# Decoder layer with self-attention, latent cross-attention and a top-two expert feed-forward

A Trainium2 kernel in raw Bass, and a series of changes to it. Each change is traced through the code, then its result is given.

The kernel keeps the activations in SBUF as `x3` and runs three phases over them: self-attention in 256-row blocks, cross-attention against a compressed context, and an eight-expert feed-forward with top-two routing, the last two in four blocks of 512 rows. `Program` collects steps per engine queue; each compute step raises its engine's counter and each DMA its channel's, and a step's `after` names turn into waits on the counts that were last recorded under those names. Inside `pr.loop`, a name not yet set in the body becomes a `Carried` wait on the value from before the loop or from the previous trip. Many matmul inputs are split into high and low `F32R` parts and multiplied in three products that accumulate in one PSUM bank; ScalarE and VectorE evacuate the banks. `pr.barrier()` separates the phases, whose SBUF buffers overlay each other through `Space` offsets.

## The inputs

The reference program's inputs, by name, type and shape:

~~~text
x: float32 [32, 64, 256]
ctx_512: float32 [32, 64, 64]
L0_attn_ln_q_g: float32 [256]
L0_attn_ln_q_b: float32 [256]
L0_attn_Wq: float32 [256, 256]
L0_attn_bq: float32 [256]
L0_attn_ln_kv_g: float32 [256]
L0_attn_ln_kv_b: float32 [256]
L0_attn_Wkv: float32 [256, 512]
L0_attn_bkv: float32 [512]
L0_attn_ln_h_g: float32 [16]
L0_attn_ln_h_b: float32 [16]
L0_attn_Wo: float32 [256, 256]
L0_attn_bo: float32 [256]
L0_xattn_Wq: float32 [2048, 256]
L0_xattn_w_kc_q: float32 [16, 128, 192]
L0_xattn_w_kc_kv: float32 [16, 128, 64]
L0_xattn_W_qr: float32 [16, 192, 64]
L0_xattn_W_kr: float32 [16, 64, 64]
L0_xattn_Wo: float32 [256, 2048]
L0_ffn_Wr: float32 [256, 8]
L0_ffn_Wg: float32 [8, 256, 256]
L0_ffn_Wu: float32 [8, 256, 256]
L0_ffn_Wd: float32 [8, 256, 256]
~~~

## The kernel

This version passes the check below. Parts that the changes do not touch are left out, as marked.

~~~python
from contextlib import ExitStack, contextmanager
import numpy as np
import concourse.bass as bass
from concourse import mybir
F32 = mybir.dt.float32
F32R = mybir.dt.float32r
I32 = mybir.dt.int32
ALU = mybir.AluOpType
ACT = mybir.ActivationFunctionType
AX = mybir.AxisListType.X
EPS = 1e-5
B, S, D = 32, 64, 256
P = 128
NT = B * S // P
KD = D // P
H, HD = 16, 16
NP = H // 2
VW = 2 * HD + 2
XH, XK, XC, XQ = 16, 128, 64, 192
HQ = XQ // 2
E, F = 8, 256
KF = F // P
def constants():
# ... lines 24 to 33 left out
    def angles(pos, dim):
        inv = (np.float32(1.0) / np.float32(10000.0) ** (np.arange(0, dim, 2, dtype=np.float32) / np.float32(dim))).astype(np.float32)
        return (pos.astype(np.float32)[:, None] * inv[None, :]).astype(np.float32).astype(np.float64)
# ... lines 37 to 53 left out
    c["before"] = np.tile((i[None, :] < i[:, None]).astype(np.float64).reshape(1, -1), (P, 1))
    c["power"] = np.tile(np.array([[-0.5, -0.5, 0.5, 0.5] + [-0.5] * 32]), (P, 1))
    return {k: np.ascontiguousarray(v, dtype=np.float32) for k, v in c.items()}
class Counter:
    def __init__(self, sem, step):
        self.sem, self.step, self.counts = sem, step, [0]
    def count_up(self, k):
        self.counts += [0] * (k + 1 - len(self.counts))
        self.counts[k] += 1
        return Done(self, k, self.counts[k])
class Done:
    def __init__(self, counter, k, n):
        self.counter, self.k, self.n = counter, k, n
class Carried:
    def __init__(self, name, k, first):
        self.name, self.k, self.first = name, k, first
class Program:
    def __init__(self, nc, ctx):
# ... lines 72 to 74 left out
        self.counters = {e: Counter(self.semaphore("done_" + e), 1) for e in self.queues if e != "sync"}
# ... lines 76 to 79 left out
    def semaphore(self, name):
        return self.ctx.enter_context(self.nc.semaphore(name))
    @property
    def k(self):
        return len(self.trips) - 1
    def segment(self, trips):
        self.trips.append(trips)
        for q in self.queues.values():
            q.append([])
    @contextmanager
    def loop(self, trips):
        self.segment(trips)
        self.inside = set()
        yield
        self.finals[self.k] = dict(self.last)
        self.segment(1)
    def ref(self, name):
        if self.trips[-1] > 1 and name not in self.inside:
            return Carried(name, self.k, self.last.get(name))
        return self.last.get(name)
    def do(self, engine, fn, after=(), name=None):
        done = self.counters[engine].count_up(self.k)
        self.add(engine, fn, after, self.counters[engine])
        return self.named(name, done)
    def dma(self, channel, fn, after=(), name=None, engine="sync"):
        if channel not in self.channels:
            self.channels[channel] = Counter(self.semaphore("dma_" + channel), 16)
# ... lines 107 to 109 left out
    def named(self, name, done):
        if name:
            self.last[name] = done
            if self.trips[-1] > 1:
                self.inside.add(name)
        return done
    def add(self, engine, fn, after, counter):
        after = [self.ref(a) if isinstance(a, str) else a for a in after] + self.gate.pop(engine, [])
        self.queues[engine][-1].append((fn, [a for a in after if a], counter))
    def barrier(self):
        ends = [Done(c, self.k, 0) for c in list(self.counters.values()) + list(self.channels.values())]
        for d in ends:
            d.n = d.counter.counts[self.k] if self.k < len(d.counter.counts) else 0
        self.gate = {e: list(ends) for e in self.queues}
    def base(self, c, k):
        return sum(n * t for n, t in zip(c.counts[:k], self.trips[:k]))
    def count(self, c, k):
        return c.counts[k] if k < len(c.counts) else 0
    def value(self, d, k):
        if isinstance(d, Carried):
# ... lines 130 to 133 left out
            c, per = end.counter, self.count(end.counter, k)
            assert self.base(c, k) >= 1, "a wait for a register's value needs to be positive"
            const = max(self.base(c, k) - per + end.n, 1)
            if first and first[0][0] is c:
# ... lines 138 to 143 left out
    def emit(self):
        with self.nc.Block() as block:
            for engine, segments in self.queues.items():
                def body(e, segments=segments):
                    known = {}
                    for k, steps in enumerate(segments):
# ... lines 150 to 152 left out
                        if self.trips[k] == 1:
                            self.run(e, steps, waits, None, known)
                            continue
                        for w in waits:
# ... lines 157 to 179 left out
    def __init__(self, nc, start):
        self.nc, self.at = nc, start
# ... lines 182 to 186 left out
def decoder(nc, a, const_dram, const_at, out, phases=3):
    ctx = ExitStack()
    with ctx:
        pr = Program(nc, ctx)
        T = lambda fn, after=(), name=None: pr.do("tensor", fn, after, name)
        V = lambda fn, after=(), name=None: pr.do("vector", fn, after, name)
        A = lambda fn, after=(), name=None: pr.do("scalar", fn, after, name)
        G = lambda fn, after=(), name=None: pr.do("gpsimd", fn, after, name)
        ctx.enter_context(nc.allow_non_contiguous_dma(reason="small parameter vectors"))
        bank = [ctx.enter_context(nc.psum_tensor(f"bank{i}", [P, 512], F32)) for i in range(8)]
# ... lines 197 to 199 left out
        C = lambda name: cst[:, const_at[name][0]:const_at[name][1]]
# ... lines 201 to 216 left out
        ex = [keep(f"ex{i}", [P, 512]) for i in range(2)]
        xhat = keep("xhat", [P, 4, D])
        xth = keep("xth", [P, KD, 512], F32R)
        xtl = keep("xtl", [P, KD, 512], F32R)
        ident = C("ident")
        s1 = Space(nc, keep.at)
        yr = [Space(nc, s1.at)("yr0", [P, 2, 512])]
        w1 = s1("w1", [P, KD, 3 * D])
        w1h, w1l = s1("w1h", [P, KD, 3 * D], F32R), s1("w1l", [P, KD, 3 * D], F32R)
        wo1 = s1("wo1", [P, KD, D])
        lncol = s1("lncol", [P, 4, KD])
        hcol = s1("hcol", [P, 2])
        kcol = s1("kcol", [P, 2, 2])
        bwide = s1("bwide", [P, 2, KD, P])
        brow = s1("brow", [P, 4 * D])
        crow = s1("crow", [P, 3 * D])
        cvT = s1("cvT", [P, KD, P])
        borow = s1("borow", [P, D])
        crh, crl = s1("crh", [P, 512], F32R), s1("crl", [P, 512], F32R)
        onesr = s1("onesr", [P, P], F32R)
        qkb = s1("qkb", [P, 2, 512])
        prod = [s1(f"prod{i}", [P, 512]) for i in range(4)]
        yr.append(s1("yr1", [P, 2, 512]))
        sq = s1("sq", [P, 2, 512])
        hsum = s1("hsum", [P, 64])
        hvar = s1("hvar", [P, 64])
        half_v = s1("half_v", [P, 64])
        newton = s1("newton", [P, 64])
        hstd = s1("hstd", [P, 64])
        qT = [s1(f"qT{i}", [P, 2, 256]) for i in range(2)]
        kbd = [s1(f"kbd{i}", [P, 2, 4, P]) for i in range(2)]
        vbd = [s1(f"vbd{i}", [P, 4, NP * VW]) for i in range(2)]
        rden = s1("rden", [P, 2, 16])
        an = s1("an", [P, 2, D])
        aT = s1("aT", [P, KD, 256])
        w2 = Space(nc, keep.at)
        wbh = w2("wbh", [P, KD, 2, XH * HQ], F32R)
        wbl = w2("wbl", [P, KD, 2, XH * HQ], F32R)
        wqk = w2("wqk", [P, 4, 2, 2, 2, P])
        wop = w2("wop", [P, NP, D])
        third = max(s1.at, w2.at)
        s2 = Space(nc, third)
        wq_s = s2("wq_s", [P, XH, D])
        wkc_s = s2("wkc_s", [P, XH, XQ])
        wqr_s = s2("wqr_s", [HQ, XH, 2, XC])
        wkr_s = s2("wkr_s", [XC, XH, XC])
        wkv_s = s2("wkv_s", [P, XH, XC])
        wo_s = s2("wo_s", [P, 2, XH * XK])
        woT = Space(nc, third)("woT", [P, XH, D])
        wqrT = s2("wqrT", [XC, 8, 4 * HQ])
        wkrT = s2("wkrT", [XC, XH, XC])
# ... lines 268 to 279 left out
        s3 = Space(nc, keep.at)
        wgh, wgl = s3("wgh", [P, E, KD, F], F32R), s3("wgl", [P, E, KD, F], F32R)
        wuh, wul = s3("wuh", [P, E, KD, F], F32R), s3("wul", [P, E, KD, F], F32R)
        assert s3.at <= w2.at - 4 * NP * D
        s4 = Space(nc, w2.at)
        wr, wrh, wrl = s4("wr", [P, KD, E]), s4("wrh", [P, KD, E], F32R), s4("wrl", [P, KD, E], F32R)
        ew = s4("ew", [P, 4, E])
        emax = s4("emax", [P, 4])
        esum = s4("esum", [P, 4])
        rank = s4("rank", [P, 4, E])
        cmpa, cmpb = s4("cmpa", [P, 4, E, E]), s4("cmpb", [P, 4, E, E])
        assert s4.at <= third
        sg = [s4(f"sg{i}", [P, 512]) for i in range(2)]
        gu = [s4(f"gu{i}", [P, 512]) for i in range(2)]
        hhh = [s4(f"hhh{i}", [P, KF, 512], F32R) for i in range(2)]
        hhl = [s4(f"hhl{i}", [P, KF, 512], F32R) for i in range(2)]
        s5 = Space(nc, max(s4.at, rotated_at))
        raw = [s5(f"raw{i}", [P, 3, KD, F]) for i in range(3)]
        assert s5.at <= queries_at
        wdh, wdl = s5("wdh", [P, E, KF, D], F32R), s5("wdl", [P, E, KF, D], F32R)
        def mm(e, o, l, r, start, stop):
            return e.matmul(o, l, r, start=start, stop=stop, skip_group_check=True)
        def mm3(e, o, lh, ll, rh, rl, start, stop):
            mm(e, o, lh, rh, start, False)
            mm(e, o, lh, rl, False, False)
            return mm(e, o, ll, rh, False, stop)
        def tiles(first, n):
            def at(i):
# ... lines 308 to 370 left out
        def value_bias_T(e, i):
            for k in range(KD):
                last = e.transpose(bank[2][:, k * P:(k + 1) * P], crow[:, 2 * D + k * P:2 * D + (k + 1) * P], ident)
            return last
        t = T(value_bias_T, [t, dcst])
        t = A(lambda e, i: e.activation(cvT[:, :, :], bank[2][:, 0:2 * P].rearrange("p (k c) -> p k c", k=KD), ACT.Copy), [t])
        def out_bias(e, i):
            for k in range(KD):
                last = mm(e, bank[3][:, 0:D], cvT[:, k, :], wo1[:, k, :], k == 0, k == KD - 1)
            return last
# ... lines 381 to 399 left out
            def scale():
                for t in range(n):
                    V(lambda e, i, t=t: e.tensor_scalar(xhat[:, t, :], xs(t)(i), mv[:, t, 0:1], rstd[:, t:t + 1],
                                                        ALU.subtract, ALU.mult), ["rstd", "xhatT"], "xhat")
# ... lines 404 to 409 left out
        def normed_T(c):
            at = slice(256 * c, 256 * c + 256)
            yield from idle(1)
            def xhat_T(e, i):
                for k in range(KD):
                    for t in range(2):
                        last = e.transpose(bank[0][:, k * 256 + t * P:k * 256 + (t + 1) * P], xhat[:, t, k * P:(k + 1) * P], ident)
                return last
            T(xhat_T, ["xhat", "bank0", dcst], "xhatT")
            src = bank[0][:, :].rearrange("p (k n) -> p k n", k=KD)
            A(lambda e, i: e.activation(xth[:, :, at], src, ACT.Copy), ["xhatT", f"proj{c}"], "xth")
            V(lambda e, i: e.tensor_tensor(xtl[:, :, at], src, xth[:, :, at].bitcast(F32), ALU.subtract), ["xth", f"proj{c}"], "bank0")
            pr.named(f"xt{c}", pr.last["bank0"])
            V(lambda e, i: e.tensor_copy(hrow[c][:, 0:2], top[:, 2:4]), ["hrow_read"])
            V(lambda e, i: e.tensor_scalar(hrow[c][:, 2:4], rstd[:, 2:4], 4.0, None, ALU.mult), ["rstd", "hrow_read"], f"hrow{c}")
            pr.named("hstd", pr.last[f"hrow{c}"])
        cols = lambda c, t: slice(256 * c + t * P, 256 * c + (t + 1) * P)
        def project_rotate(c):
            yield from idle(5)
            for t in range(2):
                def qk(e, i, t=t):
                    o = bank[1 + t]
                    mm(e, o[:, :], onesr[0:1, :], crh[0:1, :], True, False)
                    mm(e, o[:, :], onesr[0:1, :], crl[0:1, :], False, False)
                    for k in range(KD):
                        last = mm3(e, o[:, :], xth[:, k, cols(c, t)], xtl[:, k, cols(c, t)],
                                   w1h[:, k, 0:512], w1l[:, k, 0:512], False, k == KD - 1)
                    return last
                T(qk, [f"xt{c}", f"bank{1 + t}", "w1l", "crow_split"], "qk")
                A(lambda e, i, t=t: e.activation(qkb[:, t, :], bank[1 + t][:, :], ACT.Copy), ["qk", "rot_g", "rot_v"], f"bank{1 + t}")
                pr.named("qkb", pr.last[f"bank{1 + t}"])
                yield from idle(2 - t)
            pair = qkb[:, :, :].rearrange("p t (h f two) -> p (t h) f two", f=8, two=2)
            ev, od = pair[:, :, :, 0], pair[:, :, :, 1]
            yp = yr[c][:, :, :].rearrange("p t (h f two) -> p (t h) f two", f=8, two=2)
            cc = C("rotc").rearrange("p (o f) -> p o f", o=1).broadcast_to([P, 64, 8])
            ss = C("rots").rearrange("p (o f) -> p o f", o=1).broadcast_to([P, 64, 8])
            pv = [q[:, :].rearrange("p (h f) -> p h f", f=8) for q in prod]
            G(lambda e, i: e.tensor_tensor(pv[2], ev, ss, ALU.mult), ["qkb", "rot_g"], "p2")
            V(lambda e, i: e.tensor_tensor(pv[3], od, cc, ALU.mult), ["qkb", "rot_g"], "p3")
            G(lambda e, i: e.tensor_tensor(yp[:, :, :, 1], pv[2], pv[3], ALU.add), ["p2", "p3", f"ynT{c}"], "rot_g")
            V(lambda e, i: e.tensor_tensor(pv[0], ev, cc, ALU.mult), ["qkb", "rot_v"], "p0")
            yield
            V(lambda e, i: e.tensor_tensor(pv[1], od, ss, ALU.mult), ["qkb", "rot_v"], "p1")
            V(lambda e, i: e.tensor_tensor(yp[:, :, :, 0], pv[0], pv[1], ALU.subtract), ["p0", "p1", f"ynT{c}"], "rot_v")
        def head_norm(c):
            def vv(e, i):
                for t in range(2):
                    for k in range(KD):
                        last = mm3(e, bank[1][:, t * D:(t + 1) * D], xth[:, k, cols(c, t)], xtl[:, k, cols(c, t)],
                                   w1h[:, k, 512:768], w1l[:, k, 512:768], k == 0, k == KD - 1)
                return last
            y3 = yr[c][:, :, :].rearrange("p t (h d) -> p (t h) d", d=HD)
# ... lines 463 to 500 left out
                def yn_T(e, i, t=t):
                    for n in range(4):
                        last = e.transpose(bank[0][:, n * P:(n + 1) * P], yr[c][:, t, n * P:(n + 1) * P], ident)
                    return last
# ... lines 505 to 517 left out
            def step_copy():
                A(lambda e, i: e.activation(ssb[p2][:, :], bank[s][:, :], ACT.Copy), [f"S{s}", f"ssbT{p2}"], f"ssb{p2}")
            def step_T():
                def go(e, i):
                    for n in range(4):
                        last = e.transpose(bank[tb][:, n * P:(n + 1) * P], ssb[p2][:, n * P:(n + 1) * P], ident)
                    return last
# ... lines 525 to 529 left out
            def step_maxT():
                T(lambda e, i: e.transpose(mrow, mhl[:, :].bitcast(F32), ident), ["mlow", "maxT"] + list(free), "maxTT")
                V(lambda e, i: e.tensor_copy(maxT[:, :], mrow), ["maxTT", "shift"], "maxT")
            def step_shift():
                def go(e, i):
                    for n in range(4):
                        last = mm(e, bank[s][:, n * P:(n + 1) * P], sel[:, n, :], maxT[:, :], False, n == 3)
                    return last
# ... lines 538 to 551 left out
        def attention(c):
            def scores(j):
                def go(e, i):
                    for tt in range(2):
                        for b in range(4):
                            r = slice(32 * j, 32 * j + 32)
                            last = mm(e, bank[3 + j % 2][:, (tt * 4 + b) * 64:(tt * 4 + b + 1) * 64],
                                      kbd[c][r, tt, b, :], qT[c][r, tt, b * 64:(b + 1) * 64],
                                      tt == 0 and b == 0, tt == 1 and b == 3)
                    return last
                T(go, [f"keys{c}", f"ex{j % 2}"], f"S{3 + j % 2}")
                pr.named(f"scores{c}", pr.last[f"S{3 + j % 2}"])
            steps = [softmax_steps(j, 3 + j % 2, 0.25, 5, bank[6][0:16, NP * VW:NP * VW + P]) for j in range(4)]
            yield
            scores(0)
            steps[0][0]()
            yield
            for j in range(4):
                steps[j][1]()
                if j:
                    weighted_values(j - 1, c)
                if j < 3:
                    scores(j + 1)
                    steps[j + 1][0]()
                steps[j][2]()
                yield
                steps[j][3]()
                yield
        def attention_out(blk, c):
# ... lines 581 to 597 left out
            def an_T(e, i):
                for k in range(KD):
                    for t in range(2):
                        last = e.transpose(bank[0][:, k * 256 + t * P:k * 256 + (t + 1) * P], an[:, t, k * P:(k + 1) * P], ident)
                return last
            T(an_T, ["an", "bank0"], "anT")
# ... lines 604 to 606 left out
            def proj_out(e, i):
                for t in range(2):
                    for k in range(KD):
                        last = mm(e, bank[2][:, t * 256:(t + 1) * 256], aT[:, k, t * P:(t + 1) * P], wo1[:, k, :], k == 0, k == KD - 1)
                return last
            T(proj_out, ["aT", "bank2"], "attn_out")
            yield
            V(lambda e, i: e.tensor_tensor(two(i), bank[2][:, :], two(i), ALU.add), ["attn_out", "xb"], "bank2")
        def interleave(*parts):
            parts = list(parts)
            while parts:
                for g in list(parts):
                    try:
                        next(g)
                    except StopIteration:
                        parts.remove(g)
        def idle(n):
            for _ in range(n):
                yield
        def period(b, of=None):
            of = of or (lambda n: lambda i: n)
            has = lambda n: 0 <= n < NT // 2
            parts = [attention(b % 2)] if has(b) else []
            if has(b - 1):
                parts.append(attention_out(of(b - 1), (b - 1) % 2))
            if has(b + 1):
                parts.append(head_norm((b + 1) % 2))
            if has(b + 2):
                parts.append(normed_T((b + 2) % 2))
                parts.append(project_rotate((b + 2) % 2))
            if has(b + 3):
                parts.append(normed(of(b + 3), (b + 3) % 2))
            interleave(*parts)
        for b in range(-3, 1):
            period(b)
        with pr.loop(2):
            for b in (1, 2):
                period(b, lambda n: lambda i: 2 * i + n)
        for b in range(5, 9):
            period(b)
        pr.barrier()
        def expert_load(n, after=()):
            for w, name in enumerate(["L0_ffn_Wg", "L0_ffn_Wu", "L0_ffn_Wd"]):
                pr.dma(f"raw{n % 3}", lambda e, i, w=w, name=name: e.dma_start(
                    raw[n % 3][:, w, :, :], a[name][n].rearrange("(k p) f -> p k f", p=P)), list(after) + [f"split{n % 3}", f"wd{n - 3}"])
# ... lines 652 to 659 left out
        if phases >= 2:
            bi = [0]
            def fold(mms, evacs):
                n = bi[0] % 8
                bi[0] += 1
                t = T(lambda e, i: mms(e, bank[n]), [f"fb{n}", dst[-1]])
                for eng, f in evacs(bank[n]):
                    t = (A if eng == "A" else V)(f, [t])
                pr.named(f"fb{n}", t)
                return t
            G(lambda e, i: e.memset(wqk[:, :, :, :, :, :], 0.0), name="wqk0")
            for hp in range(NP):
                for k in range(KD):
                    def mms(e, o, hp=hp, k=k):
                        for g in range(2):
                            last = mm(e, o[:, g * XQ:(g + 1) * XQ], wq_s[:, 2 * hp + g, k * P:(k + 1) * P], wkc_s[:, 2 * hp + g, :], True, True)
                        return last
# ... lines 677 to 682 left out
            for g8 in range(8):
                def mms(e, o, g8=g8):
                    for h in range(4):
                        last = e.transpose(o[0:XC, h * HQ:(h + 1) * HQ], wqr_s[:, (g8 // 2) * 4 + h, g8 % 2, :], ident[0:HQ, 0:HQ])
                    return last
                fold(mms, lambda o, g8=g8: [("A", lambda e, i: e.activation(wqrT[:, g8, :], o[0:XC, 0:4 * HQ], ACT.Copy))])
            for g in range(2):
                def mms(e, o, g=g):
                    for h in range(8):
                        last = e.transpose(o[0:XC, h * 64:(h + 1) * 64], wkr_s[:, 8 * g + h, :], ident[0:XC, 0:XC])
                    return last
                t = fold(mms, lambda o, g=g: [("A", lambda e, i: e.activation(
                    wkrT[:, 8 * g:8 * g + 8, :], o[0:XC, :].rearrange("p (h d) -> p h d", d=XC), ACT.Copy))])
            rows = {(0, 0): [(0, 96)], (1, 0): [(96, 128)], (1, 1): [(0, 64)], (2, 1): [(64, 128)],
                    (2, 2): [(0, 32)], (3, 2): [(32, 64), (64, 128)]}
            for (h, j), spans in rows.items():
                def mms(e, o, h=h, j=j):
                    for g8 in range(8):
                        last = mm(e, o[:, g8 * 64:(g8 + 1) * 64], wqrT[:, g8, j * P:(j + 1) * P], wkrT[:, (g8 // 2) * 4 + h, :], True, True)
                    return last
                def evacs(o, h=h, j=j, spans=spans):
                    pair, kt = h // 2, j - h // 2
                    res = []
                    for lo, hi in spans:
                        res.append(("A", lambda e, i, lo=lo, hi=hi: e.activation(
                            wqk[lo:hi, :, pair, :, kt, 64 * (h % 2):64 * (h % 2) + 64],
                            o[lo:hi, :].rearrange("p (g t d) -> p g t d", g=4, t=2), ACT.Copy)))
                    return res
                pr.gate.setdefault("tensor", []).append(t)
                pr.gate.setdefault("scalar", []).append(pr.last["wqk0"])
                fold(mms, evacs)
            for g in range(8):
                def mms(e, o, g=g):
                    for h in range(2):
                        for t in range(2):
                            last = e.transpose(o[:, (h * 2 + t) * P:(h * 2 + t + 1) * P], wo_s[:, t, (2 * g + h) * P:(2 * g + h + 1) * P], ident)
                    return last
                pr.gate.setdefault("vector", []).append(folded)
                t = fold(mms, lambda o, g=g: [("V", lambda e, i: e.tensor_copy(
                    woT[:, 2 * g:2 * g + 2, :], o[:, :].rearrange("p (h n) -> p h n", h=2)))])
            for g in range(4):
                def mms(e, o, g=g):
                    for q in range(2):
                        for h2 in range(2):
                            h = 4 * g + 2 * q + h2
                            last = mm(e, o[64 * h2:64 * h2 + 64, q * D:(q + 1) * D], wkv_s[:, h, :], woT[:, h, :], True, True)
                    return last
                pr.gate.setdefault("tensor", []).append(t)
                fold(mms, lambda o, g=g: [("A", lambda e, i: e.activation(
                    wop[:, 2 * g:2 * g + 2, :], o[:, :].rearrange("p (q n) -> p q n", q=2), ACT.Copy))])
            pr.barrier()
            cv = a["ctx_512"].rearrange("b l d -> l b d")
            def context_load(blk):
                for h in range(2):
                    def go(e, i, h=h):
                        f = blk(i)
                        src = cv[:, f * 8:f * 8 + 8, :] if isinstance(f, int) else cv[:, bass.ds(f * 8, 8), :]
                        return e.dma_start(ctxs[64 * h:64 * h + 64, :, :], src)
                    pr.dma("ctx", go, ["kvt"])
            def context(blk):
                bc = lambda n, lo, hi: C(n)[:, lo:hi].rearrange("p (o d) -> p o d", o=1).broadcast_to([P, 8, hi - lo])
                hc = XC // 2
                G(lambda e, i: e.tensor_tensor(kvr[:, :, :], ctxs[:, :, :], bc("kvc", 0, XC), ALU.mult), ["ctx", "kvbd", "kvt"], "kv_c")
                G(lambda e, i: e.tensor_tensor(kvt[:, :, 0:hc], ctxs[:, :, hc:XC], bc("kvs", 0, hc), ALU.mult), ["kvr"])
                G(lambda e, i: e.tensor_tensor(kvt[:, :, hc:XC], ctxs[:, :, 0:hc], bc("kvs", hc, XC), ALU.mult), ["kvr"], "kvt")
                G(lambda e, i: e.tensor_tensor(kvr[:, :, :], kvr[:, :, :], kvt[:, :, :], ALU.add), ["kv_c", "kvt"], "kvr")
            def context_diag():
                for h2 in range(2):
                    G(lambda e, i, h2=h2: e.tensor_tensor(
                        kvbd[:, :, 64 * h2:64 * h2 + 64], kvr[:, :, :],
                        C("half")[:, h2:h2 + 1].rearrange("p (o d) -> p o d", o=1).broadcast_to([P, 8, XC]), ALU.mult),
                        ["kvr", "ctxv", "kvbdT_ps"], "kvbd")
            def context_diag_T():
# ... lines 756 to 760 left out
                for n in range(2):
                    A(lambda e, i, n=n: e.activation(kvbdT[:, 4 * n:4 * n + 4, :], bank[6 + n][:, :].rearrange("p (b c) -> p b c", c=P), ACT.Copy),
                      ["kvbdT_ps", "S2", "S3"], "kvbdT")
            def norm_vectors(blk, after):
                layer_norm("cross", lambda t: tiles(lambda i: 4 * blk(i) + t, 1), 4, False, after)()
            def norm_T(k, half):
                at, o = slice(256 * half, 256 * half + 256), bank[7][:, 256:512]
                def go(e, i):
                    for t in range(2):
                        last = e.transpose(o[:, t * P:(t + 1) * P], xhat[:, 2 * half + t, k * P:(k + 1) * P], ident)
                    return last
                T(go, ["xhat", "xtl", "x_cross", "kvbdT", "maxT"], "xhatT")
                A(lambda e, i: e.activation(xth[:, k, at], o, ACT.Copy), ["xhatT", "proj"], "xth")
                V(lambda e, i: e.tensor_tensor(xtl[:, k, at], o, xth[:, k, at].bitcast(F32), ALU.subtract), ["xth", "proj"], "xtl")
            def queries(beside):
                def half_products(g, j):
                    n = (3 * g + j) % 2
                    for half in range(2):
                        def go(e, i, half=half):
                            for k in range(KD):
                                lo = (4 * HQ * g) + P * j
# ... lines 782 to 839 left out
                def spread_a(b):
                    T(lambda e, i: e.transpose(bank[4][0:16, 0:P], ihl[:, :].bitcast(F32), ident), ["ilow", "invT"], "invTT")
                    V(lambda e, i: e.tensor_copy(invT[:, :], bank[4][0:16, 0:P]), ["invTT", "spread"], "invT")
# ... lines 843 to 883 left out
            def cross_out(blk, t):
                one = tiles(lambda i: 4 * blk(i) + t, 1)
                for part in range(2):
                    mine = range(part * NP // 2, (part + 1) * NP // 2)
                    def go(e, i, mine=mine):
                        for n in mine:
                            last = mm(e, bank[7][:, 256:512], qc[:, n, t * P:(t + 1) * P], wop[:, n, :], n == mine[0], n == mine[-1])
                        return last
                    T(go, [f"cn{(2 * t + 1) % 2}", "x_cross", "xtl", "maxT"], "cross_out")
                    V(lambda e, i: e.tensor_tensor(one(i), bank[7][:, 256:512], one(i), ALU.add), ["cross_out"], "x_cross")
                    if not part:
                        yield
            def beside_attention(blk):
                for k, half in ((0, 0), (0, 1), (1, 0), (1, 1)):
                    norm_T(k, half)
                    yield
                for t in range(3):
                    yield from cross_out(blk, t)
                    yield
            def experts_ahead():
                pr.dma("wr", lambda e, i: e.dma_start(wr[:, :, :], a["L0_ffn_Wr"].rearrange("(k p) n -> p k n", p=P)))
                for n in range(3):
                    expert_load(n, ["proj", "lat", "rope0", "rope1"])
                yield from idle(2)
                for n in range(3):
                    for w in range(2):
                        expert_split(n, w, ["lat"])
                        yield
                V(lambda e, i: e.tensor_copy(wrh[:, :, :], wr[:, :, :]), ["wr"], "wrh")
                V(lambda e, i: e.tensor_tensor(wrl[:, :, :], wr[:, :, :], wrh[:, :, :].bitcast(F32), ALU.subtract), ["wrh"], "wrl")
            def ahead(blk):
                context_load(blk)
                yield
                context(blk)
            def block2(blk, nxt):
                def beside(n):
                    if n == 2:
                        context_diag()
                    if n == 9:
                        context_diag_T()
                    if n == 5:
                        norm_vectors(nxt or (lambda i: 0), [])
                queries(beside)
                interleave(cross_attention(), beside_attention(blk), ahead(nxt) if nxt else experts_ahead())
                interleave(cross_out(blk, 3))
            interleave(ahead(lambda i: 0))
            norm_vectors(lambda i: 0, [])
            for k, half in ((0, 0), (0, 1), (1, 0), (1, 1)):
                norm_T(k, half)
            with pr.loop(3):
                block2(lambda i: i, lambda i: i + 1)
            block2(lambda i: 3, None)
            pr.barrier()
        if phases >= 3:
            def norm3(blk):
                return layer_norm("ffn", lambda t: tiles(lambda i: 4 * blk(i) + t, 1), 4, False, [])
            def norm3_T():
                for k in range(KD):
                    def go(e, i, k=k):
                        for t in range(4):
                            last = e.transpose(bank[6 + k][:, t * P:(t + 1) * P], xhat[:, t, k * P:(k + 1) * P], ident)
                        return last
                    T(go, ["xhat", "xtl", "elog"], f"xhatT{k}")
                pr.named("xhatT", pr.last["xhatT1"])
            def high3():
                for k in range(KD):
                    A(lambda e, i, k=k: e.activation(xth[:, k, :], bank[6 + k][:, :], ACT.Copy), [f"xhatT{k}", "proj"], f"xth{k}")
                pr.named("xth", pr.last["xth1"])
            def low3():
                for k in range(KD):
                    V(lambda e, i, k=k: e.tensor_tensor(xtl[:, k, :], bank[6 + k][:, :], xth[:, k, :].bitcast(F32), ALU.subtract), [f"xth{k}", "proj"], "xtl")
            bc = lambda v: v[:, :].rearrange("p (t o) -> p t o", o=1).broadcast_to([P, 4, E])
            def route():
                def logits(e, i):
                    for t in range(4):
                        for k in range(KD):
                            last = mm3(e, bank[6][:, t * E:(t + 1) * E], xth[:, k, t * P:(t + 1) * P], xtl[:, k, t * P:(t + 1) * P],
                                       wrh[:, k, :], wrl[:, k, :], k == 0, k == KD - 1)
                    return last
                T(logits, ["xtl", "wrl"], "logits")
                l3 = bank[6][:, 0:4 * E].rearrange("p (t n) -> p t n", n=E)
                V(lambda e, i: e.tensor_reduce(emax[:, :], l3, AX, ALU.max), ["logits", "ffn_acc"], "emax")
                V(lambda e, i: e.tensor_tensor(ew[:, :, :], l3, bc(emax), ALU.subtract), ["emax", "ffn_acc"], "elog")
                A(lambda e, i: e.activation(ew[:, :, :], ew[:, :, :], ACT.Exp), ["elog"], "eexp")
            def route_top():
                mine = ew[:, :, :].rearrange("p t (i o) -> p t i o", o=1).broadcast_to([P, 4, E, E])
                other = ew[:, :, :].rearrange("p t (o j) -> p t o j", o=1).broadcast_to([P, 4, E, E])
                before = C("before").rearrange("p (o i j) -> p o i j", o=1, j=E).broadcast_to([P, 4, E, E])
                V(lambda e, i: e.tensor_tensor(cmpa[:, :, :, :], other, mine, ALU.is_gt), ["eexp"], "cmpa")
                V(lambda e, i: e.tensor_tensor(cmpb[:, :, :, :], other, mine, ALU.is_equal), ["eexp"], "cmpb")
                V(lambda e, i: e.tensor_tensor(cmpb[:, :, :, :], cmpb[:, :, :, :], before, ALU.mult), ["cmpb"], "cmpb")
                V(lambda e, i: e.tensor_tensor(cmpa[:, :, :, :], cmpa[:, :, :, :], cmpb[:, :, :, :], ALU.add), ["cmpa", "cmpb"], "cmpa")
                V(lambda e, i: e.tensor_reduce(rank[:, :, :], cmpa[:, :, :, :], AX, ALU.add), ["cmpa"], "rank")
                V(lambda e, i: e.scalar_tensor_tensor(ew[:, :, :], rank[:, :, :], 2.0, ew[:, :, :], ALU.is_lt, ALU.mult), ["rank"], "top_two")
                V(lambda e, i: e.tensor_reduce(esum[:, :], ew[:, :, :], AX, ALU.add), ["top_two"], "esum")
                V(lambda e, i: e.reciprocal(esum[:, :], esum[:, :]), ["esum"], "esum")
                V(lambda e, i: e.tensor_tensor(ew[:, :, :], ew[:, :, :], bc(esum), ALU.mult), ["esum"], "ew")
            def gate_up(n):
                p2 = n % 2
                for f in range(KF):
                    for w, (hi, lo) in enumerate(((wgh, wgl), (wuh, wul))):
                        def go(e, i, f=f, w=w, hi=hi, lo=lo):
                            for k in range(KD):
                                last = mm3(e, bank[2 * w + f][:, :], hi[:, n, k, f * P:(f + 1) * P], lo[:, n, k, f * P:(f + 1) * P],
                                           xth[:, k, :], xtl[:, k, :], k == 0, k == KD - 1)
                            return last
                        T(go, ["xth", "xtl", f"gu{f}", f"we{n}"], "proj")
                        pr.named(f"gu_ps{w}", pr.last["proj"])
                    A(lambda e, i, f=f: e.activation(sg[f][:, :], bank[f][:, :], ACT.Silu), ["gu_ps0", f"gu{f}"], f"silu{f}")
                    V(lambda e, i, f=f: e.tensor_tensor(gu[f][:, :], bank[2 + f][:, :], sg[f][:, :], ALU.mult),
                      ["gu_ps1", f"silu{f}", f"hlow{f}"], f"gu{f}")
                    A(lambda e, i, f=f: e.activation(hhh[p2][:, f, :], gu[f][:, :], ACT.Copy), [f"gu{f}", f"down{p2}"], f"hhigh{f}")
                    (V if f else G)(lambda e, i, f=f: e.tensor_tensor(hhl[p2][:, f, :], gu[f][:, :], hhh[p2][:, f, :].bitcast(F32), ALU.subtract),
                      [f"hhigh{f}"], f"hlow{f}")
                    pr.named(f"hh{p2}_{f}", pr.last[f"hlow{f}"])
            def down(n, blk):
                p2 = n % 2
                for half in range(2):
                    def go(e, i, half=half):
                        for t in range(2):
                            for k in range(KF):
                                tt = 2 * half + t
                                at = slice(tt * P, (tt + 1) * P)
                                last = mm3(e, bank[4 + half][:, t * D:(t + 1) * D], hhh[p2][:, k, at], hhl[p2][:, k, at],
                                           wdh[:, n, k, :], wdl[:, n, k, :], k == 0, k == KF - 1)
                        return last
                    T(go, [f"hh{p2}_0", f"hh{p2}_1", f"acc{half}", f"wd{n}"], f"down{p2}")
                    for t in range(2):
                        tt = 2 * half + t
                        one = tiles(lambda i, tt=tt: 4 * blk(i) + tt, 1)
                        V(lambda e, i, t=t, tt=tt, one=one, half=half: e.scalar_tensor_tensor(
                            one(i), bank[4 + half][:, t * D:(t + 1) * D], ew[:, tt, n:n + 1], one(i), ALU.mult, ALU.add),
                          [f"down{p2}", "ew", f"acc{half}", "xhat"], f"acc{half}")
                        pr.named("ffn_acc", pr.last[f"acc{half}"])
            ov = out.rearrange("b s d -> (b s) d").rearrange("(t p) d -> p t d", p=P)
            def block3(blk, nxt, weights=False):
                for n in range(E):
                    gate_up(n)
                    if n == 0:
                        route_top()
                    if weights and n + 3 < E:
                        expert_load(n + 3)
                        for w in range(3):
                            expert_split(n + 3, w)
                    if n == E - 2 and nxt:
                        norm3_T()
                    if n == E - 1 and nxt:
                        high3()
                    if n:
                        down(n - 1, blk)
                    if n == 2 and nxt:
                        scale = norm3(nxt)
                    if n == 4 and nxt:
                        scale()
                if nxt:
                    low3()
                down(E - 1, blk)
                def store(e, i):
                    f = blk(i)
                    d = ov[:, f * 4:f * 4 + 4, :] if isinstance(f, int) else ov[:, bass.ds(f * 4, 4), :]
                    s = x3[:, f * 4:f * 4 + 4, :] if isinstance(f, int) else x3[:, bass.ds(f * 4, 4), :]
                    return e.dma_start(d, s)
                pr.dma("out", store, ["ffn_acc"])
                if nxt:
                    route()
            route()
            for n in range(3):
                expert_split(n, 2)
            block3(lambda i: 0, lambda i: 1, True)
            with pr.loop(2):
                block3(lambda i: i + 1, lambda i: i + 2)
            block3(lambda i: 3, None)
            pr.barrier()
            pr.add("sync", lambda e, i: e.nop(), [], None)
        else:
            ov = out.rearrange("b s d -> (b s) d").rearrange("(t p) d -> p t d", p=P)
            pr.dma("out", lambda e, i: e.dma_start(ov, x3))
            pr.barrier()
            pr.add("sync", lambda e, i: e.nop(), [], None)
        pr.emit()
_INS = ["x", "ctx_512", "L0_attn_ln_q_g", "L0_attn_ln_q_b", "L0_attn_Wq", "L0_attn_bq", "L0_attn_ln_kv_g", "L0_attn_ln_kv_b",
        "L0_attn_Wkv", "L0_attn_bkv", "L0_attn_ln_h_g", "L0_attn_ln_h_b", "L0_attn_Wo", "L0_attn_bo", "L0_xattn_Wq",
        "L0_xattn_w_kc_q", "L0_xattn_w_kc_kv", "L0_xattn_W_qr", "L0_xattn_W_kr", "L0_xattn_Wo", "L0_ffn_Wr", "L0_ffn_Wg",
        "L0_ffn_Wu", "L0_ffn_Wd"]
PHASES = 3
def kernel(**inputs):
    import concourse.bacc as bacc
    from concourse.bass_utils import run_bass_kernel_spmd
    nc = bacc.Bacc("TRN2", target_bir_lowering=False, num_devices=1)
    arrays, aps = {}, {}
    def give(name, array):
        arrays[f"in_{name}"] = array
        return nc.dram_tensor(f"in_{name}", array.shape, mybir.dt.from_np(array.dtype), kind="ExternalInput").ap()
    for name in _INS:
        aps[name] = give(name, np.ascontiguousarray(inputs[name]))
    parts, at, n = [], {}, 0
    for name, c in constants().items():
        at[name] = (n, n + c.shape[1])
        n += c.shape[1]
        parts.append(c)
    at["_"] = n
    const = give("constants", np.ascontiguousarray(np.concatenate(parts, axis=1)))
    out = nc.dram_tensor("out", (B, S, D), F32, kind="ExternalOutput").ap()
    decoder(nc, aps, const, at, out, PHASES)
    return run_bass_kernel_spmd(nc, [arrays], core_ids=[0]).results[0]["out"]
~~~

## The check

Each version is built for the chip and then run in the instruction-level simulator with its race detector on. The run must end, and the outputs must be finite and agree with the reference within bounds. A version can fail by a data race (a PSUM bank conflict among them), a semaphore race, a deadlock, NaN or inf, wrong values, a read of memory that it has not written, or a refusal by the build. The simulator fills memory that was never written with NaN and refuses most reads of bytes that still belong to an earlier tile.

## Change 1, to the kernel above

~~~diff
--- before.py
+++ after.py
@@ -286,8 +286,8 @@
         ew = s4("ew", [P, 4, E])
         emax = s4("emax", [P, 4])
         esum = s4("esum", [P, 4])
-        rank = s4("rank", [P, 4, E])
-        cmpa, cmpb = s4("cmpa", [P, 4, E, E]), s4("cmpb", [P, 4, E, E])
+        rank = s4("rank", [P, E])
+        cmpa, cmpb = s4("cmpa", [P, E, E]), s4("cmpb", [P, E, E])
         assert s4.at <= third
         sg = [s4(f"sg{i}", [P, 512]) for i in range(2)]
         gu = [s4(f"gu{i}", [P, 512]) for i in range(2)]
@@ -952,7 +952,6 @@
             def low3():
                 for k in range(KD):
                     V(lambda e, i, k=k: e.tensor_tensor(xtl[:, k, :], bank[6 + k][:, :], xth[:, k, :].bitcast(F32), ALU.subtract), [f"xth{k}", "proj"], "xtl")
-            bc = lambda v: v[:, :].rearrange("p (t o) -> p t o", o=1).broadcast_to([P, 4, E])
             def route():
                 def logits(e, i):
                     for t in range(4):
@@ -962,20 +961,21 @@
                     return last
                 T(logits, ["xtl", "wrl"], "logits")
                 l3 = bank[6][:, 0:4 * E].rearrange("p (t n) -> p t n", n=E)
+                bc = lambda v: v[:, :].rearrange("p (t o) -> p t o", o=1).broadcast_to([P, 4, E])
                 V(lambda e, i: e.tensor_reduce(emax[:, :], l3, AX, ALU.max), ["logits", "ffn_acc"], "emax")
                 V(lambda e, i: e.tensor_tensor(ew[:, :, :], l3, bc(emax), ALU.subtract), ["emax", "ffn_acc"], "elog")
                 A(lambda e, i: e.activation(ew[:, :, :], ew[:, :, :], ACT.Exp), ["elog"], "eexp")
-            def route_top():
-                mine = ew[:, :, :].rearrange("p t (i o) -> p t i o", o=1).broadcast_to([P, 4, E, E])
-                other = ew[:, :, :].rearrange("p t (o j) -> p t o j", o=1).broadcast_to([P, 4, E, E])
-                before = C("before").rearrange("p (o i j) -> p o i j", o=1, j=E).broadcast_to([P, 4, E, E])
-                V(lambda e, i: e.tensor_tensor(cmpa[:, :, :, :], other, mine, ALU.is_gt), ["eexp"], "cmpa")
-                V(lambda e, i: e.tensor_tensor(cmpb[:, :, :, :], other, mine, ALU.is_equal), ["eexp"], "cmpb")
-                V(lambda e, i: e.tensor_tensor(cmpb[:, :, :, :], cmpb[:, :, :, :], before, ALU.mult), ["cmpb"], "cmpb")
-                V(lambda e, i: e.tensor_tensor(cmpa[:, :, :, :], cmpa[:, :, :, :], cmpb[:, :, :, :], ALU.add), ["cmpa", "cmpb"], "cmpa")
-                V(lambda e, i: e.tensor_reduce(rank[:, :, :], cmpa[:, :, :, :], AX, ALU.add), ["cmpa"], "rank")
-                V(lambda e, i: e.scalar_tensor_tensor(ew[:, :, :], rank[:, :, :], 2.0, ew[:, :, :], ALU.is_lt, ALU.mult), ["rank"], "top_two")
-                V(lambda e, i: e.tensor_reduce(esum[:, :], ew[:, :, :], AX, ALU.add), ["top_two"], "esum")
+                before = C("before").rearrange("p (i j) -> p i j", j=E)
+                for t in range(4):
+                    mine = ew[:, t, :].rearrange("p (i o) -> p i o", o=1).broadcast_to([P, E, E])
+                    other = ew[:, t, :].rearrange("p (o j) -> p o j", o=1).broadcast_to([P, E, E])
+                    V(lambda e, i, mine=mine, other=other: e.tensor_tensor(cmpa[:, :, :], other, mine, ALU.is_gt), ["eexp", "rank"], "cmpa")
+                    V(lambda e, i, mine=mine, other=other: e.tensor_tensor(cmpb[:, :, :], other, mine, ALU.is_equal), ["eexp", "rank"], "cmpb")
+                    V(lambda e, i: e.tensor_tensor(cmpb[:, :, :], cmpb[:, :, :], before, ALU.mult), ["cmpb"], "cmpb")
+                    V(lambda e, i: e.tensor_tensor(cmpa[:, :, :], cmpa[:, :, :], cmpb[:, :, :], ALU.add), ["cmpa", "cmpb"], "cmpa")
+                    V(lambda e, i: e.tensor_reduce(rank[:, :], cmpa[:, :, :], AX, ALU.add), ["cmpa"], "rank")
+                    V(lambda e, i, t=t: e.scalar_tensor_tensor(ew[:, t, :], rank[:, :], 2.0, ew[:, t, :], ALU.is_lt, ALU.mult), ["rank"], "rank")
+                V(lambda e, i: e.tensor_reduce(esum[:, :], ew[:, :, :], AX, ALU.add), ["rank"], "esum")
                 V(lambda e, i: e.reciprocal(esum[:, :], esum[:, :]), ["esum"], "esum")
                 V(lambda e, i: e.tensor_tensor(ew[:, :, :], ew[:, :, :], bc(esum), ALU.mult), ["esum"], "ew")
             def gate_up(n):
@@ -1019,8 +1019,6 @@
             def block3(blk, nxt, weights=False):
                 for n in range(E):
                     gate_up(n)
-                    if n == 0:
-                        route_top()
                     if weights and n + 3 < E:
                         expert_load(n + 3)
                         for w in range(3):
~~~

The change computes the routing rank one token tile at a time, in `rank` and `cmpa`/`cmpb` buffers a quarter the size, and moves this work from `route_top` into `route`. Two things are to be checked: whether the reused names "rank" and "cmpb" order every reuse of `rank`, `cmpa` and `cmpb` across the four tiles, and whether each `down` reads the finished `ew` of its own block.

Each tile issues six VectorE steps. `is_gt` and `is_equal` write `cmpa` and `cmpb` after ["eexp", "rank"]; the multiply waits on "cmpb", the add on "cmpa" and "cmpb", the reduce on "cmpa". The closing `scalar_tensor_tensor` waits on "rank" and takes that name itself. `last` keeps the newest count, so the next tile's two writers wait for this closing step. It stood behind the reduce that read `cmpa`, and the reduce behind the add that read `cmpb`. The next reduce into `rank` follows the next "cmpa". Except that a tile's `is_gt` and `is_equal`, which write different buffers, do not wait for each other, the 24 steps form one chain, and `mine`, `other` and `t` are default arguments, so every reuse is ordered.

`esum` waits on the fourth tile's "rank", and only the final multiply is named "ew". Every update in `down` lists "ew"; in the loop this is a `Carried` wait, since `route` ends the body. `block3` queues `down(E - 1, blk)` before `route()`, whose first write of `ew` waits on "ffn_acc", the last update. Old weights are read before they are replaced, and each `down` gets its own block's finished `ew`.

Verdict: it passes the check.

Result: the version passed the check.

## Change 2, to the kernel above

~~~diff
--- before.py
+++ after.py
@@ -1,4 +1,5 @@
 from contextlib import ExitStack, contextmanager
+from itertools import islice
 import numpy as np
 import concourse.bass as bass
 from concourse import mybir
@@ -223,7 +224,6 @@
         yr = [Space(nc, s1.at)("yr0", [P, 2, 512])]
         w1 = s1("w1", [P, KD, 3 * D])
         w1h, w1l = s1("w1h", [P, KD, 3 * D], F32R), s1("w1l", [P, KD, 3 * D], F32R)
-        wo1 = s1("wo1", [P, KD, D])
         lncol = s1("lncol", [P, 4, KD])
         hcol = s1("hcol", [P, 2])
         kcol = s1("kcol", [P, 2, 2])
@@ -231,18 +231,20 @@
         brow = s1("brow", [P, 4 * D])
         crow = s1("crow", [P, 3 * D])
         cvT = s1("cvT", [P, KD, P])
-        borow = s1("borow", [P, D])
         crh, crl = s1("crh", [P, 512], F32R), s1("crl", [P, 512], F32R)
         onesr = s1("onesr", [P, P], F32R)
         qkb = s1("qkb", [P, 2, 512])
+        yr.append(s1("yr1", [P, 2, 512]))
         prod = [s1(f"prod{i}", [P, 512]) for i in range(4)]
-        yr.append(s1("yr1", [P, 2, 512]))
         sq = s1("sq", [P, 2, 512])
         hsum = s1("hsum", [P, 64])
         hvar = s1("hvar", [P, 64])
         half_v = s1("half_v", [P, 64])
         newton = s1("newton", [P, 64])
         hstd = s1("hstd", [P, 64])
+        kept_at = s1.at
+        wo1 = s1("wo1", [P, KD, D])
+        borow = s1("borow", [P, D])
         qT = [s1(f"qT{i}", [P, 2, 256]) for i in range(2)]
         kbd = [s1(f"kbd{i}", [P, 2, 4, P]) for i in range(2)]
         vbd = [s1(f"vbd{i}", [P, 4, NP * VW]) for i in range(2)]
@@ -252,6 +254,7 @@
         w2 = Space(nc, keep.at)
         wbh = w2("wbh", [P, KD, 2, XH * HQ], F32R)
         wbl = w2("wbl", [P, KD, 2, XH * HQ], F32R)
+        assert w2.at <= kept_at
         wqk = w2("wqk", [P, 4, 2, 2, 2, P])
         wop = w2("wop", [P, NP, D])
         third = max(s1.at, w2.at)
@@ -708,18 +711,8 @@
                             wqk[lo:hi, :, pair, :, kt, 64 * (h % 2):64 * (h % 2) + 64],
                             o[lo:hi, :].rearrange("p (g t d) -> p g t d", g=4, t=2), ACT.Copy)))
                     return res
-                pr.gate.setdefault("tensor", []).append(t)
                 pr.gate.setdefault("scalar", []).append(pr.last["wqk0"])
                 fold(mms, evacs)
-            for g in range(8):
-                def mms(e, o, g=g):
-                    for h in range(2):
-                        for t in range(2):
-                            last = e.transpose(o[:, (h * 2 + t) * P:(h * 2 + t + 1) * P], wo_s[:, t, (2 * g + h) * P:(2 * g + h + 1) * P], ident)
-                    return last
-                pr.gate.setdefault("vector", []).append(folded)
-                t = fold(mms, lambda o, g=g: [("V", lambda e, i: e.tensor_copy(
-                    woT[:, 2 * g:2 * g + 2, :], o[:, :].rearrange("p (h n) -> p h n", h=2)))])
             for g in range(4):
                 def mms(e, o, g=g):
                     for q in range(2):
@@ -727,7 +720,6 @@
                             h = 4 * g + 2 * q + h2
                             last = mm(e, o[64 * h2:64 * h2 + 64, q * D:(q + 1) * D], wkv_s[:, h, :], woT[:, h, :], True, True)
                     return last
-                pr.gate.setdefault("tensor", []).append(t)
                 fold(mms, lambda o, g=g: [("A", lambda e, i: e.activation(
                     wop[:, 2 * g:2 * g + 2, :], o[:, :].rearrange("p (q n) -> p q n", q=2), ACT.Copy))])
             pr.barrier()
@@ -927,9 +919,6 @@
                 interleave(cross_attention(), beside_attention(blk), ahead(nxt) if nxt else experts_ahead())
                 interleave(cross_out(blk, 3))
             interleave(ahead(lambda i: 0))
-            norm_vectors(lambda i: 0, [])
-            for k, half in ((0, 0), (0, 1), (1, 0), (1, 1)):
-                norm_T(k, half)
             with pr.loop(3):
                 block2(lambda i: i, lambda i: i + 1)
             block2(lambda i: 3, None)
~~~

The change reorders the first-phase buffers, adds an assertion on `kept_at`, and removes two tensor gates, the `wo_s` transposes, and the `norm_vectors` and `norm_T` calls before the cross-attention loop. Two things are to be checked: whether `wqrT`, `wkrT` and `woT` are fully written before the matmuls that read them, and whether `xth` and `xtl` hold block 0's cross-attention input when the first `queries` runs.

`fold` advances one bank per call, modulo 8, and its tensor step, gates aside, waits only on `[f"fb{n}", dst[-1]]`. Eight folds write `wqrT`, two write `wkrT`, and the first `rows` fold follows. Its bank was last used eight folds earlier, by the `wqrT` fold with `g8` = 2, so its wait covers ScalarE only through that evacuation. With the tensor gate on `t` gone, the remaining gate holds ScalarE, not TensorE.

ScalarE is strict FIFO (the Trainium skill, "PSUM — Partial Sum Buffer"): `g8` = 3 to 7 come next, and the first `wkrT` evacuation is sixth after the one waited for. The `wkrT` transposes ahead on TensorE wait only for `g8` = 0 and 1. The first matmul, with `h` = 0 and `g8` = 0, reads `wqrT[:, 0]`, which is written, and `wkrT[:, 0, :]`, whose write no wait covers. It can read unwritten memory.

Two further faults stand later in the program: the `tensor_copy` into `woT` is gone, and the first `queries` finds phase-one data in `xth` and `xtl`. The `wkrT` read comes before both.

Verdict: it reads memory that it has not written, or goes out of bounds.

Result: the version read memory that it had not written, or went out of bounds.

~~~text
RuntimeError: Attempt to read data for sbuf tensor wkrT_123 (id: 80) accessed memory that's uninitialized
~~~

## Change 3, on top of change 1

This one passes the check and is taken as given; later changes start from it.

~~~diff
--- before.py
+++ after.py
@@ -620,10 +620,13 @@
                         next(g)
                     except StopIteration:
                         parts.remove(g)
+        def chain(*parts):
+            for g in parts:
+                yield from g
         def idle(n):
             for _ in range(n):
                 yield
-        def period(b, of=None):
+        def period(b, of=None, **beside):
             of = of or (lambda n: lambda i: n)
             has = lambda n: 0 <= n < NT // 2
             parts = [attention(b % 2)] if has(b) else []
~~~

## Change 4, on top of change 3

~~~diff
--- before.py
+++ after.py
@@ -429,13 +429,15 @@
             for t in range(2):
                 def qk(e, i, t=t):
                     o = bank[1 + t]
-                    mm(e, o[:, :], onesr[0:1, :], crh[0:1, :], True, False)
-                    mm(e, o[:, :], onesr[0:1, :], crl[0:1, :], False, False)
                     for k in range(KD):
                         last = mm3(e, o[:, :], xth[:, k, cols(c, t)], xtl[:, k, cols(c, t)],
-                                   w1h[:, k, 0:512], w1l[:, k, 0:512], False, k == KD - 1)
-                    return last
-                T(qk, [f"xt{c}", f"bank{1 + t}", "w1l", "crow_split"], "qk")
+                                   w1h[:, k, 0:512], w1l[:, k, 0:512], k == 0, False)
+                    return last
+                def bias(e, i, t=t):
+                    mm(e, bank[1 + t][:, :], onesr[0:1, :], crh[0:1, :], False, False)
+                    return mm(e, bank[1 + t][:, :], onesr[0:1, :], crl[0:1, :], False, True)
+                T(qk, [f"xt{c}", f"bank{1 + t}", "w1l"])
+                T(bias, ["crow_split"], "qk")
                 A(lambda e, i, t=t: e.activation(qkb[:, t, :], bank[1 + t][:, :], ACT.Copy), ["qk", "rot_g", "rot_v"], f"bank{1 + t}")
                 pr.named("qkb", pr.last[f"bank{1 + t}"])
                 yield from idle(2 - t)
@@ -626,7 +628,7 @@
         def idle(n):
             for _ in range(n):
                 yield
-        def period(b, of=None, **beside):
+        def period(b, of=None):
             of = of or (lambda n: lambda i: n)
             has = lambda n: 0 <= n < NT // 2
             parts = [attention(b % 2)] if has(b) else []
~~~

The change moves the two bias matmuls of `project_rotate` from the start of each accumulation group to its end, in a separate tensor step, and drops the `beside` parameter of `period`. Two things are to be checked: whether the start flags make each bank hold exactly projection plus bias, and whether the waits left on `qk`, `bias` and the evacuation cover `onesr`, `crh`, `crl` and both steps' completion.

`qk` issues six matmuls into `bank[1 + t]`, three per `k`; only the first has `start` true, at `k == 0`. It writes 128 partitions by 512 columns, the whole bank, so it clears and then sets every `has_written` bit, and the other five add (the Trainium skill, "PSUM — Partial Sum Buffer"). `bias` then issues two matmuls with `start` false on the same 128 by 512 elements, adding `crh` and `crl`. No `yield` separates `T(qk, ...)` from `T(bias, ...)`, so they are adjacent in the tensor queue and no other group opens between them. The bank holds projection plus bias, each once.

`qk` waits on `xt{c}`, `bank{1 + t}` and "w1l" and no longer reads `onesr`, `crh` or `crl`. `bias`, their only reader here, is queued behind those three waits and adds "crow_split". The unnamed `qk` step still raises its count by one; "qk" now records the count of `bias`, one higher. Matmuls complete in program order, so the evacuation sees all eight. The printed calls of `period` pass only `b` and `of`, so its signature still fits.

Verdict: it passes the check.

Result: the version passed the check.
